# A change to a kernel

A Trainium2 kernel in raw Bass. Each change is traced through the code before it is run; then its result is given, and at the end why.

## The inputs

From the reference program:

~~~python
kernel_name = 'mk_adaln_ffn_d2_seqx_r4_0ea196'
~~~

The reference program's inputs, by name, type and shape:

~~~text
x: float32 [8, 512, 256]
itok_B_0_8: int32 [8]
itok_B_0_7: int32 [8]
L0_cond_W1: float32 [10, 256, 64]
L0_cond_b1: float32 [10, 64]
L0_cond_W2: float32 [10, 64, 256]
L0_cond_b2: float32 [10, 256]
L0_cond_gamma: float32 [10, 256]
L0_cond_beta: float32 [10, 256]
L0_ffn_W1: float32 [1024, 256]
L0_ffn_b1: float32 [1024]
L0_ffn_W2: float32 [256, 1024]
L0_ffn_b2: float32 [256]
L1_cond_weight: float32 [8, 256, 256]
L1_cond_bias: float32 [8, 256]
L1_ffn_w1: float32 [1024, 256]
L1_ffn_conv_w: float32 [1024, 1, 3]
L1_ffn_conv_b: float32 [1024]
L1_ffn_w2: float32 [256, 1024]
~~~

## The kernel

This version passes the check below. Parts that the changes do not touch are left out, as marked.

~~~python
from contextlib import ExitStack
import numpy as np
import concourse.bass as bass
from concourse import mybir
ALU = mybir.AluOpType
ACT = mybir.ActivationFunctionType
AX_X = mybir.AxisListType.X
F32 = mybir.dt.float32
F16 = mybir.dt.float16
BF16 = mybir.dt.bfloat16
I32 = mybir.dt.int32
P = 128
OFFSET = 1536.0
ROUND = float(3 << 22) + 0x6600
QMAX = 127.0
QEPS = 1e-5
LN_EPS = 1e-5
def build_program(nc, t):
    B, S, D = t["x"].shape
    H = t["w1a"].shape[1]
    A = t["cw1"].shape[2]
    L = t["cw1"].shape[0]
    NS = t["cwl1"].shape[0]
    KD = D // P
    KH = H // P
    TB = S // P
    PAIRS = B * TB // 2
    NW = float(H * D)
    assert TB == 4 and KD == 2 and KH == 8 and S == 512 and A == 64 and B % 2 == 0
    with ExitStack() as ctx:
        def sb(name, shape, dt=F32):
            return ctx.enter_context(nc.sbuf_tensor(name, shape, dt))
        def sem(name):
            return ctx.enter_context(nc.semaphore(name))
        def sems(name, n):
            return [sem(f"{name}{k}") for k in range(n)]
        def wait(eng, s, n):
            if isinstance(n, int) and n <= 0:
                return
            eng.wait_ge(s, n)
        psum = ctx.enter_context(nc.psum_tensor("banks", [P, 8, 512], F32))
        def bank(k, n=1):
            return psum[:, k, :] if n == 1 else psum[:, k:k + n, :]
        def bank16(k, dt):
            return psum[:, k, :].bitcast(dt)
        id32 = sb("id32", [P, P])
        id16 = sb("id16", [P, P], F16)
        idb = sb("idb", [P, P], BF16)
        ones = sb("ones", [P, P])
        nhalf = sb("nhalf", [P, 2])
        mask9 = sb("mask9", [9, 3])
        ids_sb = sb("ids_sb", [1, 2 * B], I32)
        raw_all = sb("raw_all", [P, 4, KD * H])
        raw = [raw_all[:, n, :] for n in range(4)]
        tern = [sb(f"tern{n}", [P, KD * H], BF16) for n in range(4)]
        wsum = sb("wsum", [P, 4])
        ws = sb("ws", [P, 4])
        thr = sb("thr", [P, 4])
        nthr = sb("nthr", [P, 4])
        iws = sb("iws", [P, 4])
        bias9b = sb("bias9b", [9, H], BF16)
        b2f = sb("b2f", [P, D])
        taps = sb("taps", [P, KH, 3])
        convb = sb("convb", [P, KH])
        w_up0 = tern[0][:, :].rearrange("p (k h) -> p k h", k=KD)
# ... lines 66 to 84 left out
        sz = sb("sz", [P, 2])
        qsz = [sb(f"qsz{k}", [P, 2]) for k in range(2)]
        dqz = [sb(f"dqz{k}", [P, 2]) for k in range(2)]
# ... lines 88 to 96 left out
        am1 = [sb(f"am1_{k}", [P, 1]) for k in range(2)]
        s1 = [sb(f"s1_{k}", [P, 1]) for k in range(2)]
        qs1 = [sb(f"qs1_{k}", [P, 1]) for k in range(2)]
        dq1 = [[sb(f"dq1_{r}_{k}", [P, 1]) for k in range(2)] for r in range(2)]
        r1 = [sb(f"r1_{k}", [P, H]) for k in range(2)]
        q1T = [sb(f"q1T{k}", [P, KH, P], BF16) for k in range(2)]
        xb = sb("xb", [P, PAIRS, 2, D])
        lowb = r1[0][:, :].bitcast(BF16)
        junk = r1[1][:, :].bitcast(BF16)
        x1 = [sb(f"x1_{k}", [P, 2, D]) for k in range(2)]
        BANK_AD, BANK_DN, BANK_QT, BANK_UP, BANK_T1 = 0, 1, 2, 3, 7
        s_const = sem("s_const")
        s_ident = sem("s_ident")
        s_hone = sem("s_hone")
        s_raw = sems("s_raw", 4)
        s_wsum = sem("s_wsum")
        s_wtot = sem("s_wtot")
        s_wsc = sem("s_wsc")
        s_low = sem("s_low")
        s_tern = sems("s_tern", 4)
        s_b9 = sem("s_b9")
        s_b9ready = sem("s_b9ready")
        s_ids = sem("s_ids")
        s_ldT = sem("s_ldT")
        s_ldx = sem("s_ldx")
# ... lines 122 to 136 left out
        s_dqz = sem("s_dqz")
# ... lines 138 to 144 left out
        s_am1 = sems("s_am1", 2)
        s_s1 = sems("s_s1", 2)
        s_qs1 = sems("s_qs1", 2)
# ... lines 148 to 152 left out
        s_xb = sem("s_xb")
        s_st1 = sems("s_st1", 2)
        s_dq1 = sems("s_dq1", 2)
        scratch = nc.dram_tensor("x_after_layer0", (B, P, TB, D), F32, kind="Internal").ap()
        xb_flat = xb[:, :, :, :].rearrange("p n a d -> p (n a d)")
        x2 = [sb(f"x2_{k}", [P, TB, D]) for k in range(2)]
        wl1 = [sb(f"wl1_{k}", [P, KD, D]) for k in range(2)]
        bl1 = [sb(f"bl1_{k}", [P, D]) for k in range(2)]
# ... lines 161 to 165 left out
        dqy = sb("dqy", [P, TB])
        ry = xb_flat[:, KH * S + TB * D:KH * S + 2 * TB * D].rearrange("p (t d) -> p t d", t=TB)
        yT = [sb(f"yT{k}", [P, KD, S], BF16) for k in range(2)]
        bias9 = [x[0:9].rearrange("p t d -> p (t d)") for x in (x2[0][:, :, :], x2[1][:, :, :])]
        part9 = [x[0:9, :, :].rearrange("p k d -> p (k d)").bitcast(BF16) for x in wl1]
        dqb = [sb(f"dqb{k}", [P, S]) for k in range(2)]
        up2 = xb_flat[:, 0:KH * S].rearrange("p (f s) -> p f s", f=KH)
        conv = [raw_all[:, 2 * k:2 * k + 2, :].rearrange("p a (f s) -> p (a f) s", s=S) for k in range(2)]
# ... lines 174 to 176 left out
        qs2 = [sb(f"qs2_{k}", [P, 1]) for k in range(2)]
        dq2 = [sb(f"dq2_{k}", [P, 1]) for k in range(TB)]
        xr = [sb(f"xr{k}", [P, TB, D]) for k in range(2)]
        bias9 += [x[0:9, :, :].rearrange("p t d -> p (t d)") for x in xr]
        tap2 = [sb(f"tap2_{k}", [P, 2, S]) for k in range(2)]
        o2 = [sb(f"o2_{k}", [P, D]) for k in range(2)]
        BANK_X, BANK_Y, BANK_U, BANK_C, BANK_T2, BANK_D2 = 0, 2, 3, 5, 7, 1
        KT = KH // 2
# ... lines 185 to 218 left out
        def in_slot(i, sp, lag, n):
            k = sp - lag
            if isinstance(i, int) and not 0 <= 2 * i + k < n:
                return None
            return 2 * i + k, k % 2, i + (k - k % 2) // 2
        def item(ap, n):
            return ap[bass.ds(n, 1)].squeeze(0)
        def run(slot, slot2, eng, between=None):
            slot(0, 0)
            if between:
                between()
            for k in range(1, 4):
                slot(k // 2, k % 2)
            with eng.Fori(2, B) as i:
                slot(i, 0)
                slot(i, 1)
            slot(B, 0)
            slot(B, 1)
            slot2(0, 0)
            slot(B + 1, 0)
            for k in range(1, 4):
                slot2(k // 2, k % 2)
            with eng.Fori(2, B // 2) as i:
                slot2(i, 0)
                slot2(i, 1)
            for k in range(B, B + 3):
                slot2(k // 2, k % 2)
# ... lines 246 to 252 left out
        def _(sp):
# ... lines 254 to 276 left out
            def slot(i, sp_):
                if not isinstance(i, int) or 0 <= i < B - 1:
                    if sp_ == 0:
                        load_adapter_in(i + 1)
                    else:
                        load_tokens(i + 1, 2 * i + 2)
                if (c := in_slot(i, sp_, 3, PAIRS)):
                    n, par, h = c
                    sp.wait_ge(s_x1[1], n + 1)
                    sp.dma_start(item(scratch, h)[:, 2 * par:2 * par + 2, :], x1[par][:, :, :]) \
                        .then_inc(s_st1[par], 16)
# ... lines 288 to 303 left out
            def slot2(i, sp_):
                if (a := in_slot(i, sp_, -1, B)):
                    load2(a)
                if (c := in_slot(i, sp_, 3, B)):
                    store2(c, 1)
                    store2(c, 2)
                    store2(c, 3)
                if (c := in_slot(i, sp_, 1, B)):
                    b, par, h = c
                    wait(sp, p_o[TB - 1], b - 1)
                    sp.dma_start(xr[par][:, :, :], item(scratch, b)).then_inc(p_ldr[par], 16)
                if (c := in_slot(i, sp_, 2, B)):
                    store2(c, 0)
# ... lines 317 to 326 left out
            load2((0, 0, 0))
            slot(B, 0)
            slot(B, 1)
            slot2(0, 0)
            slot(B + 1, 0)
            slot2(0, 1)
            slot2(1, 0)
            slot2(1, 1)
# ... lines 335 to 342 left out
        def _(act):
            names = ["w1a", "w2a", "w1b", "w2b"]
            act.dma_start(id32[:, :], t["ident"]).then_inc(s_const, 16)
            act.dma_start(mask9[:, :], t["mask9"]).then_inc(s_const, 16)
            act.dma_start(bias9[0][:, :], t["b1a"].to_broadcast([9, H])).then_inc(s_const, 16)
            act.dma_start(b2f[:, :], t["b2a"].to_broadcast([P, D])).then_inc(s_const, 16)
            act.dma_start(taps[:, :, :], t["taps"].rearrange("(k p) j -> p k j", p=P)).then_inc(s_const, 16)
            act.dma_start(convb[:, :], t["convb"]).then_inc(s_const, 16)
            for n in range(4):
                act.dma_start(raw[n].rearrange("p (k h) -> p k h", k=[KD, KH][n % 2]),
                              t[names[n]].rearrange("(k p) h -> p k h", p=P)).then_inc(s_raw[n], 16)
            for n in range(4):
                act.wait_ge(s_raw[n], 16)
                if n:
                    act.wait_ge(s_wsum, n)
                act.activation(junk, raw[n], ACT.Abs, accum_out=wsum[:, n:n + 1]).then_inc(s_wsum, 1)
            def slot(i, sp):
                a1, a2, b_, c_ = (in_slot(i, sp, lag, PAIRS) for lag in range(4))
                if a1 and sp == 0:
                    n, par, h = a1
                    act.wait_ge(s_hmm, h + 1)
                    act.wait_ge(s_ldT, 48 * (h + 1))
                    wait(act, s_admm, n)
                    act.activation(hT[0:A, :], bank(BANK_AD)[0:A, :], ACT.Relu, bias=cb1[:, 0:1]) \
                        .then_inc(s_relu, 1)
                if b_:
                    gelu(b_, 0)
                if c_:
                    untranspose(c_, 0)
                if a2:
                    n, par, h = a2
                    act.wait_ge(s_qsz, n + 1)
                    wait(act, s_zT, n)
                    for k in range(2):
                        ins = act.activation(rz[:, k, :], z[par][:, k, :], ACT.Copy, scale=qsz[par][:, k:k + 1],
                                             bias=ROUND)
                    ins.then_inc(s_rz, 1)
                if b_:
                    gelu(b_, 1)
                if c_:
                    untranspose(c_, 1)
                if a2:
                    act.wait_ge(s_zT, n + 1)
                    wait(act, s_up[1], n - 1)
                    act.activation(qT[par][:, :, :, :].rearrange("p a k c -> p (a k c)"),
                                   bank16(BANK_QT, F16)[:, 0:512], ACT.Copy, bias=-OFFSET)
                    act.activation(qcT[par][:, :, :].rearrange("p a c -> p (a c)"),
                                   bank16(BANK_QT, BF16)[0:9, 512:768], ACT.Copy).then_inc(s_qT, 1)
# ... lines 391 to 400 left out
                wait(act, s_dn[k], n)
                act.activation(q1T[k][:, :, :].rearrange("p k c -> p (k c)"),
                               bank16(BANK_T1, F16)[:, :], ACT.Copy, bias=-OFFSET).then_inc(s_q1T[k], 1)
            def slot2(i, sp):
                a_, b_, c_, d_ = (in_slot(i, sp, lag, B) for lag in range(4))
                def lead(k):
                    b, par, h = a_
                    act.wait_ge(p_xT[k], b + 1)
                    wait(act, p_lin[k], b)
                    act.activation(x2T[:, 2 * k:2 * k + 2, :, :].rearrange("p a k c -> p (a k c)"),
                                   bank(BANK_X), ACT.Copy).then_inc(p_xTe[k], 1)
# ... lines 412 to 433 left out
                def silu(k):
                    b, par, h = c_
                    act.wait_ge(p_cT[k], b + 1)
                    wait(act, p_r2[(k + 2) % TB], b + 1 if k >= 2 else b)
                    act.activation(g2[k % 2][:, :], bank(BANK_C, 2), ACT.Silu).then_inc(p_silu[k], 1)
                def round2(c, k):
                    b, par, h = c
                    act.wait_ge(p_qs2[k], b + 1)
                    wait(act, p_t2[(k + 2) % TB], b + 1 if k >= 2 else b)
                    act.activation(r2[k % 2][:, :], g2[k % 2][:, :], ACT.Copy, scale=qs2[k % 2][:, 0:1],
                                   bias=ROUND).then_inc(p_r2[k], 1)
# ... lines 445 to 447 left out
                    wait(act, p_dn[(k + 2) % TB], b + 1 if k >= 2 else b)
                    act.activation(q2T[k % 2][:, :, :].rearrange("p k c -> p (k c)"),
                                   bank16(BANK_T2, F16)[:, :], ACT.Copy, bias=-OFFSET).then_inc(p_q2T[k], 1)
                for q in range(4):
                    one, two = c_ if q >= 1 else d_, c_ if q >= 2 else d_
                    if a_ and q == 0:
                        lead(0)
# ... lines 455 to 465 left out
                        silu(q)
                    if one and q != 3:
                        round2(one, (q - 1) % TB)
            run(slot, slot2, act)
        @block.gpsimd
        def _(pool):
            def pwait(s, n):
                if isinstance(n, int) and n <= 0:
                    return
                pool.wait_ge(s, n)
                if not isinstance(n, int):
                    pool.nop(nofuse=True)
            pool.memset(ones[:, :], 1.0).then_inc(s_ident, 1)
            pool.memset(nhalf[:, :], -0.5).then_inc(s_ident, 1)
            pool.wait_ge(s_const, 96)
            pool.tensor_copy(id16[:, :], id32[:, :])
            pool.tensor_copy(idb[:, :], id32[:, :]).then_inc(s_ident, 1)
            pool.wait_ge(s_ident, 3)
            def slot(i, sp):
                a1, a2, b_, c_ = (in_slot(i, sp, lag, PAIRS) for lag in range(4))
                if a2:
                    n, par, h = a2
                    wait(pool, s_zT, n)
                    pwait(s_qsz, n + 1)
                    q = qsz[par]
                    pool.tensor_copy(qshi[:, :], q[:, :]).then_inc(s_split[0], 1)
                    pool.wait_ge(s_split[0], n + 1)
                    pool.tensor_tensor(qsr1[:, :], q[:, :], qshi[:, :], ALU.subtract).then_inc(s_split[1], 1)
                    pool.tensor_copy(qc[:, :, 0, :], qshi[:, :].unsqueeze(2).to_broadcast([P, 2, 3]))
                    pwait(s_split[1], n + 1)
                    pool.tensor_copy(qsmid[:, :], qsr1[:, :]).then_inc(s_split[2], 1)
                    pool.wait_ge(s_split[2], n + 1)
                    pool.tensor_tensor(qsr2[:, :], qsr1[:, :], qsmid[:, :], ALU.subtract).then_inc(s_split[3], 1)
                    pool.tensor_copy(qc[:, :, 1, :], qsmid[:, :].unsqueeze(2).to_broadcast([P, 2, 3]))
                    pwait(s_split[3], n + 1)
                    pool.tensor_copy(qc[:, :, 2, :], qsr2[:, :].unsqueeze(2).to_broadcast([P, 2, 3])) \
                        .then_inc(s_qc, 1)
                if b_:
                    round1(b_, 0)
                if a1:
                    n, par, h = a1
                    pwait(s_mv, n + 1)
                    pool.tensor_scalar(vare[:, :], mv[:, :, 1], LN_EPS, 1.0, ALU.add, ALU.mult).then_inc(s_vare, 1)
                    pool.wait_ge(s_vare, n + 1)
                    pool.tensor_tensor(rstd[:, :], vare[:, :], nhalf[:, :], ALU.pow).then_inc(s_rstd, 1)
                    pwait(s_ldx, 16 * (h + 1))
                    pool.tensor_tensor(xb[:, bass.ds(n, 1), :, :].squeeze(1), xtok[:, 2 * par:2 * par + 2, :],
                                       b2f[:, :].unsqueeze(1).to_broadcast([P, 2, D]), ALU.add).then_inc(s_xb, 1)
                if b_:
                    round1(b_, 1)
# ... lines 516 to 518 left out
                pwait(s_qs1[k], n + 1)
                pool.tensor_scalar(r1[k][:, :], g1[k][:, :], qs1[k][:, 0:1], ROUND, ALU.mult, ALU.add) \
                    .then_inc(s_r1[k], 1)
            def slot2(i, sp):
                a_, b_, c_, d_ = (in_slot(i, sp, lag, B) for lag in range(4))
                def round_y(k):
                    b, par, h = a_
                    wait(pool, p_yT, b)
                    pwait(p_qsy, b + 1)
                    for j in (2 * k, 2 * k + 1):
                        ins = pool.tensor_scalar(ry[:, j, :], y[:, j, :], qsy[:, j:j + 1], ROUND, ALU.mult, ALU.add)
                    ins.then_inc(p_ry[k], 1)
                def middle_tap(q):
                    b, par, h = b_
                    c = conv[par]
                    wait(pool, p_cT[TB - 1], b - 1)
                    pwait(p_a[q], b + 1)
                    for f in (2 * q, 2 * q + 1):
                        ins = pool.tensor_scalar(c[:, f, :], up2[:, f, :], taps[:, f, 1:2],
                                                 convb[:, f:f + 1], ALU.mult, ALU.add)
                    ins.then_inc(p_tap[q], 1)
                    pool.wait_ge(p_tap2[q], b + 1)
                    pool.wait_ge(p_tap[q], b + 1)
                    pool.tensor_tensor(c[:, 2 * q:2 * q + 2, 0:S - 1], c[:, 2 * q:2 * q + 2, 0:S - 1],
                                       tap2[q % 2][:, :, 1:S], ALU.add).then_inc(p_sum[q], 1)
                def round2(k):
                    b, par, h = c_
                    wait(pool, p_t2[(k + 2) % TB], b + 1 if k >= 2 else b)
                    pwait(p_qs2[k], b + 1)
                    pool.tensor_scalar(r2[k % 2][:, :], g2[k % 2][:, :], qs2[k % 2][:, 0:1], ROUND,
                                       ALU.mult, ALU.add).then_inc(p_r2[k], 1)
                for q in range(4):
                    if a_ and q == 2:
                        round_y(0)
                        round_y(1)
                    if b_:
                        middle_tap(q)
                    if c_ and q == 3:
                        round2(q - 1)
            run(slot, slot2, pool)
        @block.vector
        def _(dve):
            dve.memset(hT[A:A + 1, :], 1.0).then_inc(s_hone, 1)
            def ternary(n):
                dve.wait_ge(s_wtot, n + 1)
                dve.tensor_scalar(ws[:, n:n + 1], psum[:, BANK_T1, n:n + 1], 1.0 / NW, QEPS, ALU.mult, ALU.max) \
                    .then_inc(s_wsc, 1)
                dve.wait_ge(s_wsc, 2 * n + 1)
                dve.tensor_scalar(thr[:, n:n + 1], ws[:, n:n + 1], 0.5, None, ALU.mult)
                dve.tensor_scalar(nthr[:, n:n + 1], ws[:, n:n + 1], -0.5, None, ALU.mult)
                dve.reciprocal(iws[:, n:n + 1], ws[:, n:n + 1]).then_inc(s_wsc, 1)
                dve.wait_ge(s_wsc, 2 * n + 2)
                dve.wait_ge(s_raw[n], 16)
                dve.tensor_scalar(lowb, raw[n], nthr[:, n:n + 1], None, ALU.is_lt).then_inc(s_low, 1)
                dve.wait_ge(s_low, n + 1)
                dve.scalar_tensor_tensor(out=tern[n][:, :], in0=raw[n], scalar=thr[:, n:n + 1],
                                         in1=lowb, op0=ALU.is_gt, op1=ALU.subtract).then_inc(s_tern[n], 1)
            def bias_parts():
                n = [0]
                def done(ins):
                    n[0] += 1
                    ins.then_inc(s_b9, 1)
                    dve.wait_ge(s_b9, n[0])
                dve.wait_ge(s_const, 96)
                full, rest, part, rest2 = bias9
                hi, mid = part9
                out9 = bias9b[:, :]
                done(dve.tensor_scalar(part, full, iws[0:9, 0:1], None, ALU.mult))
                done(dve.tensor_copy(hi, part))
                done(dve.tensor_tensor(rest, part, hi, ALU.subtract))
                done(dve.tensor_copy(mid, rest))
                done(dve.tensor_tensor(rest2, rest, mid, ALU.subtract))
                done(dve.tensor_scalar(full, hi, mask9[:, 0:1], None, ALU.mult))
                done(dve.scalar_tensor_tensor(out=part, in0=mid, scalar=mask9[:, 1:2], in1=full,
                                              op0=ALU.mult, op1=ALU.add))
                dve.scalar_tensor_tensor(out=out9, in0=rest2, scalar=mask9[:, 2:3], in1=part,
                                         op0=ALU.mult, op1=ALU.add).then_inc(s_b9ready, 1)
            def quant_scale(am, s, qs, sem_am, sem_s, sem_qs, n):
                dve.wait_ge(sem_am, n)
                dve.tensor_scalar(s, am, QEPS, 1.0 / QMAX, ALU.max, ALU.mult).then_inc(sem_s, 1)
                dve.wait_ge(sem_s, n)
                dve.reciprocal(qs, s).then_inc(sem_qs, 1)
            def slot(i, sp):
                a1, a2, b_, c_ = (in_slot(i, sp, lag, PAIRS) for lag in range(4))
                if b_:
                    absmax1(b_, 0)
                if a1:
                    n, par, h = a1
                    dve.wait_ge(s_admm, n + 1)
                    dve.wait_ge(s_ldx, 16 * (h + 1))
                    dve.tensor_tensor(xx[:, :, :], xtok[:, 2 * par:2 * par + 2, :],
                                      bank(BANK_AD).rearrange("p (a d) -> p a d", a=2), ALU.add).then_inc(s_xx, 1)
                    dve.wait_ge(s_xx, n + 1)
                    dve.bn_stats(stats[:, 0, :], xx[:, 0, :])
                    dve.bn_stats(stats[:, 1, :], xx[:, 1, :]).then_inc(s_stats, 1)
                    dve.wait_ge(s_stats, n + 1)
                    dve.nop(nofuse=True)
                    dve.bn_aggr(mv[:, 0, :], stats[:, 0, :])
                    dve.bn_aggr(mv[:, 1, :], stats[:, 1, :]).then_inc(s_mv, 1)
                if c_:
                    final1(c_, 0)
                if b_:
                    absmax1(b_, 1)
                if a1:
                    dve.wait_ge(s_mv, n + 1)
                    dve.wait_ge(s_ldgb, 32 * (h + 1))
                    for k in range(2):
                        ins = dve.scalar_tensor_tensor(out=zg[:, k, :], in0=xx[:, k, :], scalar=mv[:, k, 0:1],
                                                       in1=gam[:, :], op0=ALU.subtract, op1=ALU.mult)
                    ins.then_inc(s_zg, 1)
                    dve.wait_ge(s_zg, n + 1)
                    dve.wait_ge(s_rstd, n + 1)
                    wait(dve, s_rz, n - 1)
                    for k in range(2):
                        ins = dve.scalar_tensor_tensor(out=z[par][:, k, :], in0=zg[:, k, :],
                                                       scalar=rstd[:, k:k + 1], in1=bet[:, :],
                                                       op0=ALU.mult, op1=ALU.add)
                    ins.then_inc(s_z, 1)
                if c_:
                    final1(c_, 1)
                if a1:
                    dve.wait_ge(s_z, n + 1)
                    dve.tensor_reduce(amz[:, :], z[par][:, :, :], AX_X, ALU.max, apply_absolute_value=True) \
                        .then_inc(s_amz, 1)
                    wait(dve, s_qc, n - 1)
                    wait(dve, s_gelu[1], n - 1)
                    quant_scale(amz[:, :], sz[:, :], qsz[par][:, :], s_amz, s_sz, s_qsz, n + 1)
                    dve.tensor_scalar(dqz[par][:, :], sz[:, :], ws[:, 0:1], None, ALU.mult).then_inc(s_dqz, 1)
            def absmax1(b_, k):
                n, par, h = b_
                dve.wait_ge(s_gelu[k], n + 1)
                dve.tensor_reduce(am1[k][:, :], g1[k][:, :], AX_X, ALU.max, apply_absolute_value=True) \
                    .then_inc(s_am1[k], 1)
                wait(dve, s_r1[k], n)
                quant_scale(am1[k][:, :], s1[k][:, :], qs1[k][:, :], s_am1[k], s_s1[k], s_qs1[k], n + 1)
                dve.tensor_scalar(dq1[par][k][:, :], s1[k][:, :], ws[:, 1:2], None, ALU.mult) \
                    .then_inc(s_dq1[k], 1)
            def final1(c_, k):
                n, par, h = c_
                dve.wait_ge(s_dn[k], n + 1)
                dve.wait_ge(s_xb, n + 1)
                wait(dve, s_st1[par], 16 * h)
                dve.wait_ge(s_dq1[k], n + 1)
                dve.scalar_tensor_tensor(out=x1[par][:, k, :], in0=bank(BANK_DN)[:, k * D:(k + 1) * D],
                                         scalar=dq1[par][k][:, 0:1], in1=xb[:, bass.ds(n, 1), k, :].squeeze(1),
                                         op0=ALU.mult, op1=ALU.add).then_inc(s_x1[k], 1)
            def slot2(i, sp):
                a_, b_, c_, d_ = (in_slot(i, sp, lag, B) for lag in range(4))
                def linear(k):
                    b, par, h = a_
                    dve.wait_ge(p_lin[k], b + 1)
                    dve.wait_ge(p_ldw[par], 32 * (h + 1))
                    wait(dve, p_ry[k], b)
                    dve.tensor_tensor(y[:, 2 * k:2 * k + 2, :], bank(BANK_Y).rearrange("p (a d) -> p a d", a=2),
                                      bl1[par][:, :].unsqueeze(1).to_broadcast([P, 2, D]), ALU.add) \
                        .then_inc(p_y[k], 1)
# ... lines 675 to 682 left out
                def dequant(q):
                    b, par, h = b_
                    dve.wait_ge(p_up[q], b + 1)
                    dve.wait_ge(p_bce, b + 1)
                    dve.tensor_tensor(up2[:, 2 * q:2 * q + 2, :], bank(BANK_U, 2),
                                      dqb[par][:, :].unsqueeze(1).to_broadcast([P, 2, S]), ALU.mult) \
                        .then_inc(p_a[q], 1)
# ... lines 690 to 716 left out
                    dve.scalar_tensor_tensor(out=o2[k % 2][:, :], in0=bank(BANK_D2)[:, (k % 2) * D:(k % 2 + 1) * D],
                                             scalar=dq2[k][:, 0:1], in1=xr[par][:, k, :],
                                             op0=ALU.mult, op1=ALU.add).then_inc(p_o[k], 1)
                for q in range(4):
                    if b_:
                        dequant(q)
                    one, three = c_ if q >= 1 else d_, c_ if q >= 3 else d_
# ... lines 724 to 732 left out
                    if a_ and q == 1:
                        linear(1)
                        scale_y()
            def other_weights():
                ternary(2)
                ternary(3)
            ternary(0)
            bias_parts()
            ternary(1)
            run(slot, slot2, dve, other_weights)
        @block.tensor
        def _(pe):
            pe.wait_ge(s_ident, 3)
            def weight_total(n):
                pe.wait_ge(s_wsum, n + 1)
                wait(pe, s_wsc, 2 * n - 1)
                pe.matmul(psum[:, BANK_T1, n:n + 1], ones[:, :], wsum[:, n:n + 1], start=True, stop=True) \
                    .then_inc(s_wtot, 1)
# ... lines 751 to 810 left out
            def slot(i, sp):
                a1, a2, b_, c_ = (in_slot(i, sp, lag, PAIRS) for lag in range(4))
                if a1 and sp == 0:
                    adapter_in(a1)
                if b_:
                    if isinstance(i, int) and (i, sp) == (1, 0):
                        pe.wait_ge(s_tern[0], 1)
                        pe.wait_ge(s_b9ready, 1)
                    up1(b_, 0)
                if c_:
                    if isinstance(i, int) and (i, sp) == (1, 1):
                        pe.wait_ge(s_tern[1], 1)
                        pe.wait_ge(s_wsc, 7)
                    transpose1(c_, 0)
                if a1:
                    adapter_out(a1)
                if b_:
                    up1(b_, 1)
                if c_:
                    down1(c_, 0)
                    transpose1(c_, 1)
                if a2:
                    transpose_z(a2)
                if c_:
                    down1(c_, 1)
            def other_totals():
                weight_total(2)
                weight_total(3)
            def slot2(i, sp):
                a_, b_, c_, d_ = (in_slot(i, sp, lag, B) for lag in range(4))
                def transpose_x(k):
                    b, par, h = a_
# ... lines 843 to 853 left out
                def linear(k):
                    b, par, h = a_
                    pe.wait_ge(p_xTe[k], b + 1)
                    pe.wait_ge(p_ldw[par], 32 * (h + 1))
                    if k == 0:
                        wait(pe, p_yTe, b)
                    else:
                        pe.wait_ge(p_y[0], b + 1)
                    for a in range(2):
                        for j in range(KD):
                            ins = pe.matmul(bank(BANK_Y)[:, a * D:(a + 1) * D], x2T[:, 2 * k + a, j, :],
                                            wl1[par][:, j, :], start=(j == 0), stop=(j == KD - 1))
                    ins.then_inc(p_lin[k], 1)
# ... lines 867 to 929 left out
                        ins = pe.matmul(bank(BANK_D2)[:, (k % 2) * D:(k % 2 + 1) * D], q2T[k % 2][:, f, :],
                                        w_dn1[:, f, :], start=(f == 0), stop=(f == KH - 1))
                    ins.then_inc(p_dn[k], 1)
                if isinstance(i, int) and (i, sp) == (0, 0):
                    pe.wait_ge(s_xx, PAIRS)
                    pe.wait_ge(s_qT, PAIRS)
                    pe.wait_ge(s_tern[3], 1)
                if isinstance(i, int) and (i, sp) == (0, 1):
                    pe.wait_ge(s_x1[1], PAIRS)
                for q in range(4):
                    two = c_ if q >= 2 else d_
                    coming = b_ if q < 3 else a_
                    if a_ and q == 0:
# ... lines 943 to 958 left out
                    if coming and q:
                        if isinstance(i, int) and (i, sp, q) == (0, 0, 3):
                            pe.wait_ge(s_gelu[1], PAIRS)
                        up(coming, (q + 1) % TB)
                    if two:
                        down2(two, (q - 2) % TB)
            weight_total(0)
            weight_total(1)
            pe.wait_ge(s_hone, 1)
            run(slot, slot2, pe, other_totals)
def kernel(x, itok_B_0_8, itok_B_0_7, L0_cond_W1, L0_cond_b1, L0_cond_W2, L0_cond_b2, L0_cond_gamma,
           L0_cond_beta, L0_ffn_W1, L0_ffn_b1, L0_ffn_W2, L0_ffn_b2, L1_cond_weight, L1_cond_bias,
           L1_ffn_w1, L1_ffn_conv_w, L1_ffn_conv_b, L1_ffn_w2):
    import concourse.bacc as bacc
    from concourse.bass_utils import run_bass_kernel_spmd
    def lay(a):
        return np.ascontiguousarray(a)
    x = np.asarray(x)
    B, S, D = x.shape
    arrays = {
# ... lines 979 to 986 left out
        "gamma": lay(L0_cond_gamma),
        "beta": lay(L0_cond_beta),
        "w1a": lay(np.asarray(L0_ffn_W1).T),
        "b1a": lay(np.asarray(L0_ffn_b1)[None, :]),
        "w2a": lay(np.asarray(L0_ffn_W2).T),
        "b2a": lay(np.asarray(L0_ffn_b2)[None, :]),
        "cwl1": lay(np.asarray(L1_cond_weight).transpose(0, 2, 1)),
# ... lines 994 to 996 left out
        "convb": lay(np.asarray(L1_ffn_conv_b).reshape(-1, P).T),
        "w2b": lay(np.asarray(L1_ffn_w2).T),
        "ident": np.eye(P, dtype=np.float32),
        "mask9": lay(np.tile(np.eye(3, dtype=np.float32), (3, 1))),
    }
    nc = bacc.Bacc("TRN2", target_bir_lowering=False, num_devices=1)
    t = {}
    for name, a in arrays.items():
        t[name] = nc.dram_tensor(f"in_{name}", a.shape, mybir.dt.from_np(a.dtype), kind="ExternalInput").ap()
    t["out"] = nc.dram_tensor("out_y", (B, S, D), F32, kind="ExternalOutput").ap()
# ... lines 1007 to 1010 left out
~~~

## The check

Each version is built for the chip and then run in the instruction-level simulator with its race detector on. The run must end, and the outputs must be finite and agree with the reference within bounds. A version can fail by a data race, a semaphore race, a deadlock, NaN or inf, wrong values, a read of memory that it has not written, or a refusal by the build. The simulator fills memory that was never written with NaN and refuses most reads of bytes that still belong to an earlier tile. The race detector takes semaphore waits and drains, with what follows from them, as order. Queue order serves between TensorE's matmuls and transposes, except in the row-tile case below; on another engine it does not order a compute instruction's write after an earlier compute instruction's read, whatever the distance. It also counts as data races, when nothing orders them, two engines on one PSUM bank and 32-partition quadrant, reads included; two matmuls from different row tiles of one tiling mode into one bank and quadrant; and two Pool instructions in which different Q7 cores both read or both write the same 16 partitions, the cores being counted from each operand's start partition. A wait on an engine's compute instruction covers its earlier compute instructions. Most reads of SBUF or PSUM bytes last written under another tensor's name are refused, padding included.

## Change 1, to the kernel above

~~~diff
--- before.py
+++ after.py
@@ -48,7 +48,6 @@
         idb = sb("idb", [P, P], BF16)
         ones = sb("ones", [P, P])
         nhalf = sb("nhalf", [P, 2])
-        mask9 = sb("mask9", [9, 3])
         ids_sb = sb("ids_sb", [1, 2 * B], I32)
         raw_all = sb("raw_all", [P, 4, KD * H])
         raw = [raw_all[:, n, :] for n in range(4)]
@@ -59,6 +58,9 @@
         nthr = sb("nthr", [P, 4])
         iws = sb("iws", [P, 4])
         bias9b = sb("bias9b", [9, H], BF16)
+        b1c = sb("b1c", [P, KH])
+        b1rest = [sb(f"b1rest{k}", [P, KH]) for k in range(3)]
+        b1parts = sb("b1parts", [P, 3, KH], BF16)
         b2f = sb("b2f", [P, D])
         taps = sb("taps", [P, KH, 3])
         convb = sb("convb", [P, KH])
@@ -101,7 +103,7 @@
         r1 = [sb(f"r1_{k}", [P, H]) for k in range(2)]
         q1T = [sb(f"q1T{k}", [P, KH, P], BF16) for k in range(2)]
         xb = sb("xb", [P, PAIRS, 2, D])
-        lowb = r1[0][:, :].bitcast(BF16)
+        lowb = xb[:, 0:2, :, :].rearrange("p n a d -> p (n a d)").bitcast(BF16)
         junk = r1[1][:, :].bitcast(BF16)
         x1 = [sb(f"x1_{k}", [P, 2, D]) for k in range(2)]
         BANK_AD, BANK_DN, BANK_QT, BANK_UP, BANK_T1 = 0, 1, 2, 3, 7
@@ -114,8 +116,9 @@
         s_wsc = sem("s_wsc")
         s_low = sem("s_low")
         s_tern = sems("s_tern", 4)
+        s_b1 = sem("s_b1")
+        s_b1dram = sem("s_b1dram")
         s_b9 = sem("s_b9")
-        s_b9ready = sem("s_b9ready")
         s_ids = sem("s_ids")
         s_ldT = sem("s_ldT")
         s_ldx = sem("s_ldx")
@@ -154,6 +157,7 @@
         s_st1 = sems("s_st1", 2)
         s_dq1 = sems("s_dq1", 2)
         scratch = nc.dram_tensor("x_after_layer0", (B, P, TB, D), F32, kind="Internal").ap()
+        b1_scratch = nc.dram_tensor("b1_parts", (3, P, KH), BF16, kind="Internal").ap()
         xb_flat = xb[:, :, :, :].rearrange("p n a d -> p (n a d)")
         x2 = [sb(f"x2_{k}", [P, TB, D]) for k in range(2)]
         wl1 = [sb(f"wl1_{k}", [P, KD, D]) for k in range(2)]
@@ -166,8 +170,6 @@
         dqy = sb("dqy", [P, TB])
         ry = xb_flat[:, KH * S + TB * D:KH * S + 2 * TB * D].rearrange("p (t d) -> p t d", t=TB)
         yT = [sb(f"yT{k}", [P, KD, S], BF16) for k in range(2)]
-        bias9 = [x[0:9].rearrange("p t d -> p (t d)") for x in (x2[0][:, :, :], x2[1][:, :, :])]
-        part9 = [x[0:9, :, :].rearrange("p k d -> p (k d)").bitcast(BF16) for x in wl1]
         dqb = [sb(f"dqb{k}", [P, S]) for k in range(2)]
         up2 = xb_flat[:, 0:KH * S].rearrange("p (f s) -> p f s", f=KH)
         conv = [raw_all[:, 2 * k:2 * k + 2, :].rearrange("p a (f s) -> p (a f) s", s=S) for k in range(2)]
@@ -177,7 +179,6 @@
         qs2 = [sb(f"qs2_{k}", [P, 1]) for k in range(2)]
         dq2 = [sb(f"dq2_{k}", [P, 1]) for k in range(TB)]
         xr = [sb(f"xr{k}", [P, TB, D]) for k in range(2)]
-        bias9 += [x[0:9, :, :].rearrange("p t d -> p (t d)") for x in xr]
         tap2 = [sb(f"tap2_{k}", [P, 2, S]) for k in range(2)]
         o2 = [sb(f"o2_{k}", [P, D]) for k in range(2)]
         BANK_X, BANK_Y, BANK_U, BANK_C, BANK_T2, BANK_D2 = 0, 2, 3, 5, 7, 1
@@ -223,19 +224,20 @@
             return 2 * i + k, k % 2, i + (k - k % 2) // 2
         def item(ap, n):
             return ap[bass.ds(n, 1)].squeeze(0)
-        def run(slot, slot2, eng, between=None):
-            slot(0, 0)
-            if between:
-                between()
-            for k in range(1, 4):
+        def run(slot, slot2, eng, after=()):
+            for k in range(4):
                 slot(k // 2, k % 2)
+                if k in after:
+                    after[k]()
             with eng.Fori(2, B) as i:
                 slot(i, 0)
                 slot(i, 1)
-            slot(B, 0)
-            slot(B, 1)
-            slot2(0, 0)
-            slot(B + 1, 0)
+            for k in range(3):
+                slot(B + k // 2, k % 2)
+                if 2 * B + k in after:
+                    after[2 * B + k]()
+                slot2(0, 0, (k,))
+            slot2(0, 0, (3,))
             for k in range(1, 4):
                 slot2(k // 2, k % 2)
             with eng.Fori(2, B // 2) as i:
@@ -327,8 +329,8 @@
             load2((0, 0, 0))
             slot(B, 0)
             slot(B, 1)
+            slot(B + 1, 0)
             slot2(0, 0)
-            slot(B + 1, 0)
             slot2(0, 1)
             slot2(1, 0)
             slot2(1, 1)
@@ -343,19 +345,26 @@
         def _(act):
             names = ["w1a", "w2a", "w1b", "w2b"]
             act.dma_start(id32[:, :], t["ident"]).then_inc(s_const, 16)
-            act.dma_start(mask9[:, :], t["mask9"]).then_inc(s_const, 16)
-            act.dma_start(bias9[0][:, :], t["b1a"].to_broadcast([9, H])).then_inc(s_const, 16)
+            act.dma_start(b1c[:, :], t["b1a"]).then_inc(s_const, 16)
             act.dma_start(b2f[:, :], t["b2a"].to_broadcast([P, D])).then_inc(s_const, 16)
             act.dma_start(taps[:, :, :], t["taps"].rearrange("(k p) j -> p k j", p=P)).then_inc(s_const, 16)
             act.dma_start(convb[:, :], t["convb"]).then_inc(s_const, 16)
             for n in range(4):
                 act.dma_start(raw[n].rearrange("p (k h) -> p k h", k=[KD, KH][n % 2]),
                               t[names[n]].rearrange("(k p) h -> p k h", p=P)).then_inc(s_raw[n], 16)
-            for n in range(4):
-                act.wait_ge(s_raw[n], 16)
-                if n:
-                    act.wait_ge(s_wsum, n)
-                act.activation(junk, raw[n], ACT.Abs, accum_out=wsum[:, n:n + 1]).then_inc(s_wsum, 1)
+            def sums(first):
+                for n in (first, first + 1):
+                    act.wait_ge(s_raw[n], 16)
+                    if n:
+                        act.wait_ge(s_wsum, n)
+                    act.activation(junk, raw[n], ACT.Abs, accum_out=wsum[:, n:n + 1]).then_inc(s_wsum, 1)
+            def bias_rows():
+                act.wait_ge(s_b1, 6)
+                act.dma_start(b1_scratch.rearrange("j p k -> p j k"), b1parts[:, :, :]).then_inc(s_b1dram, 16)
+                act.wait_ge(s_b1dram, 16)
+                for i in range(3):
+                    act.dma_start(bias9b[3 * i:3 * i + 3, :], b1_scratch.rearrange("j p k -> j (p k)")) \
+                        .then_inc(s_b9, 16)
             def slot(i, sp):
                 a1, a2, b_, c_ = (in_slot(i, sp, lag, PAIRS) for lag in range(4))
                 if a1 and sp == 0:
@@ -401,7 +410,7 @@
                 wait(act, s_dn[k], n)
                 act.activation(q1T[k][:, :, :].rearrange("p k c -> p (k c)"),
                                bank16(BANK_T1, F16)[:, :], ACT.Copy, bias=-OFFSET).then_inc(s_q1T[k], 1)
-            def slot2(i, sp):
+            def slot2(i, sp, quarters=(0, 1, 2, 3)):
                 a_, b_, c_, d_ = (in_slot(i, sp, lag, B) for lag in range(4))
                 def lead(k):
                     b, par, h = a_
@@ -448,7 +457,7 @@
                     wait(act, p_dn[(k + 2) % TB], b + 1 if k >= 2 else b)
                     act.activation(q2T[k % 2][:, :, :].rearrange("p k c -> p (k c)"),
                                    bank16(BANK_T2, F16)[:, :], ACT.Copy, bias=-OFFSET).then_inc(p_q2T[k], 1)
-                for q in range(4):
+                for q in quarters:
                     one, two = c_ if q >= 1 else d_, c_ if q >= 2 else d_
                     if a_ and q == 0:
                         lead(0)
@@ -466,7 +475,11 @@
                         silu(q)
                     if one and q != 3:
                         round2(one, (q - 1) % TB)
-            run(slot, slot2, act)
+            def first_sums():
+                sums(0)
+                sums(2)
+                bias_rows()
+            run(slot, slot2, act, {0: first_sums})
         @block.gpsimd
         def _(pool):
             def pwait(s, n):
@@ -477,7 +490,7 @@
                     pool.nop(nofuse=True)
             pool.memset(ones[:, :], 1.0).then_inc(s_ident, 1)
             pool.memset(nhalf[:, :], -0.5).then_inc(s_ident, 1)
-            pool.wait_ge(s_const, 96)
+            pool.wait_ge(s_const, 80)
             pool.tensor_copy(id16[:, :], id32[:, :])
             pool.tensor_copy(idb[:, :], id32[:, :]).then_inc(s_ident, 1)
             pool.wait_ge(s_ident, 3)
@@ -519,7 +532,7 @@
                 pwait(s_qs1[k], n + 1)
                 pool.tensor_scalar(r1[k][:, :], g1[k][:, :], qs1[k][:, 0:1], ROUND, ALU.mult, ALU.add) \
                     .then_inc(s_r1[k], 1)
-            def slot2(i, sp):
+            def slot2(i, sp, quarters=(0, 1, 2, 3)):
                 a_, b_, c_, d_ = (in_slot(i, sp, lag, B) for lag in range(4))
                 def round_y(k):
                     b, par, h = a_
@@ -547,7 +560,7 @@
                     pwait(p_qs2[k], b + 1)
                     pool.tensor_scalar(r2[k % 2][:, :], g2[k % 2][:, :], qs2[k % 2][:, 0:1], ROUND,
                                        ALU.mult, ALU.add).then_inc(p_r2[k], 1)
-                for q in range(4):
+                for q in quarters:
                     if a_ and q == 2:
                         round_y(0)
                         round_y(1)
@@ -559,7 +572,7 @@
         @block.vector
         def _(dve):
             dve.memset(hT[A:A + 1, :], 1.0).then_inc(s_hone, 1)
-            def ternary(n):
+            def weight_scale(n):
                 dve.wait_ge(s_wtot, n + 1)
                 dve.tensor_scalar(ws[:, n:n + 1], psum[:, BANK_T1, n:n + 1], 1.0 / NW, QEPS, ALU.mult, ALU.max) \
                     .then_inc(s_wsc, 1)
@@ -567,6 +580,7 @@
                 dve.tensor_scalar(thr[:, n:n + 1], ws[:, n:n + 1], 0.5, None, ALU.mult)
                 dve.tensor_scalar(nthr[:, n:n + 1], ws[:, n:n + 1], -0.5, None, ALU.mult)
                 dve.reciprocal(iws[:, n:n + 1], ws[:, n:n + 1]).then_inc(s_wsc, 1)
+            def ternary(n):
                 dve.wait_ge(s_wsc, 2 * n + 2)
                 dve.wait_ge(s_raw[n], 16)
                 dve.tensor_scalar(lowb, raw[n], nthr[:, n:n + 1], None, ALU.is_lt).then_inc(s_low, 1)
@@ -577,22 +591,18 @@
                 n = [0]
                 def done(ins):
                     n[0] += 1
-                    ins.then_inc(s_b9, 1)
-                    dve.wait_ge(s_b9, n[0])
-                dve.wait_ge(s_const, 96)
-                full, rest, part, rest2 = bias9
-                hi, mid = part9
-                out9 = bias9b[:, :]
-                done(dve.tensor_scalar(part, full, iws[0:9, 0:1], None, ALU.mult))
-                done(dve.tensor_copy(hi, part))
-                done(dve.tensor_tensor(rest, part, hi, ALU.subtract))
+                    ins.then_inc(s_b1, 1)
+                    dve.wait_ge(s_b1, n[0])
+                dve.wait_ge(s_wsc, 2)
+                dve.wait_ge(s_const, 80)
+                full, rest, rest2 = (x[:, :] for x in b1rest)
+                hi, mid, low = (b1parts[:, j, :] for j in range(3))
+                done(dve.tensor_scalar(full, b1c[:, :], iws[:, 0:1], None, ALU.mult))
+                done(dve.tensor_copy(hi, full))
+                done(dve.tensor_tensor(rest, full, hi, ALU.subtract))
                 done(dve.tensor_copy(mid, rest))
                 done(dve.tensor_tensor(rest2, rest, mid, ALU.subtract))
-                done(dve.tensor_scalar(full, hi, mask9[:, 0:1], None, ALU.mult))
-                done(dve.scalar_tensor_tensor(out=part, in0=mid, scalar=mask9[:, 1:2], in1=full,
-                                              op0=ALU.mult, op1=ALU.add))
-                dve.scalar_tensor_tensor(out=out9, in0=rest2, scalar=mask9[:, 2:3], in1=part,
-                                         op0=ALU.mult, op1=ALU.add).then_inc(s_b9ready, 1)
+                dve.tensor_copy(low, rest2).then_inc(s_b1, 1)
             def quant_scale(am, s, qs, sem_am, sem_s, sem_qs, n):
                 dve.wait_ge(sem_am, n)
                 dve.tensor_scalar(s, am, QEPS, 1.0 / QMAX, ALU.max, ALU.mult).then_inc(sem_s, 1)
@@ -608,9 +618,15 @@
                     dve.wait_ge(s_ldx, 16 * (h + 1))
                     dve.tensor_tensor(xx[:, :, :], xtok[:, 2 * par:2 * par + 2, :],
                                       bank(BANK_AD).rearrange("p (a d) -> p a d", a=2), ALU.add).then_inc(s_xx, 1)
+                if b_:
+                    scale1(b_, 0)
+                if a1:
                     dve.wait_ge(s_xx, n + 1)
                     dve.bn_stats(stats[:, 0, :], xx[:, 0, :])
                     dve.bn_stats(stats[:, 1, :], xx[:, 1, :]).then_inc(s_stats, 1)
+                if b_:
+                    inverse1(b_, 0)
+                if a1:
                     dve.wait_ge(s_stats, n + 1)
                     dve.nop(nofuse=True)
                     dve.bn_aggr(mv[:, 0, :], stats[:, 0, :])
@@ -626,6 +642,9 @@
                         ins = dve.scalar_tensor_tensor(out=zg[:, k, :], in0=xx[:, k, :], scalar=mv[:, k, 0:1],
                                                        in1=gam[:, :], op0=ALU.subtract, op1=ALU.mult)
                     ins.then_inc(s_zg, 1)
+                if b_:
+                    scale1(b_, 1)
+                if a1:
                     dve.wait_ge(s_zg, n + 1)
                     dve.wait_ge(s_rstd, n + 1)
                     wait(dve, s_rz, n - 1)
@@ -634,23 +653,37 @@
                                                        scalar=rstd[:, k:k + 1], in1=bet[:, :],
                                                        op0=ALU.mult, op1=ALU.add)
                     ins.then_inc(s_z, 1)
-                if c_:
-                    final1(c_, 1)
+                if b_:
+                    inverse1(b_, 1)
                 if a1:
                     dve.wait_ge(s_z, n + 1)
                     dve.tensor_reduce(amz[:, :], z[par][:, :, :], AX_X, ALU.max, apply_absolute_value=True) \
                         .then_inc(s_amz, 1)
+                if c_:
+                    final1(c_, 1)
+                if a1:
                     wait(dve, s_qc, n - 1)
                     wait(dve, s_gelu[1], n - 1)
                     quant_scale(amz[:, :], sz[:, :], qsz[par][:, :], s_amz, s_sz, s_qsz, n + 1)
-                    dve.tensor_scalar(dqz[par][:, :], sz[:, :], ws[:, 0:1], None, ALU.mult).then_inc(s_dqz, 1)
+                    if not isinstance(i, int) or (i, sp) != (0, 0):
+                        output_scale(par)
+            def output_scale(par):
+                dve.tensor_scalar(dqz[par][:, :], sz[:, :], ws[:, 0:1], None, ALU.mult).then_inc(s_dqz, 1)
             def absmax1(b_, k):
                 n, par, h = b_
                 dve.wait_ge(s_gelu[k], n + 1)
                 dve.tensor_reduce(am1[k][:, :], g1[k][:, :], AX_X, ALU.max, apply_absolute_value=True) \
                     .then_inc(s_am1[k], 1)
+            def scale1(b_, k):
+                n, par, h = b_
+                dve.wait_ge(s_am1[k], n + 1)
+                dve.tensor_scalar(s1[k][:, :], am1[k][:, :], QEPS, 1.0 / QMAX, ALU.max, ALU.mult) \
+                    .then_inc(s_s1[k], 1)
+            def inverse1(b_, k):
+                n, par, h = b_
                 wait(dve, s_r1[k], n)
-                quant_scale(am1[k][:, :], s1[k][:, :], qs1[k][:, :], s_am1[k], s_s1[k], s_qs1[k], n + 1)
+                dve.wait_ge(s_s1[k], n + 1)
+                dve.reciprocal(qs1[k][:, :], s1[k][:, :]).then_inc(s_qs1[k], 1)
                 dve.tensor_scalar(dq1[par][k][:, :], s1[k][:, :], ws[:, 1:2], None, ALU.mult) \
                     .then_inc(s_dq1[k], 1)
             def final1(c_, k):
@@ -662,7 +695,7 @@
                 dve.scalar_tensor_tensor(out=x1[par][:, k, :], in0=bank(BANK_DN)[:, k * D:(k + 1) * D],
                                          scalar=dq1[par][k][:, 0:1], in1=xb[:, bass.ds(n, 1), k, :].squeeze(1),
                                          op0=ALU.mult, op1=ALU.add).then_inc(s_x1[k], 1)
-            def slot2(i, sp):
+            def slot2(i, sp, quarters=(0, 1, 2, 3)):
                 a_, b_, c_, d_ = (in_slot(i, sp, lag, B) for lag in range(4))
                 def linear(k):
                     b, par, h = a_
@@ -717,7 +750,7 @@
                     dve.scalar_tensor_tensor(out=o2[k % 2][:, :], in0=bank(BANK_D2)[:, (k % 2) * D:(k % 2 + 1) * D],
                                              scalar=dq2[k][:, 0:1], in1=xr[par][:, k, :],
                                              op0=ALU.mult, op1=ALU.add).then_inc(p_o[k], 1)
-                for q in range(4):
+                for q in quarters:
                     if b_:
                         dequant(q)
                     one, three = c_ if q >= 1 else d_, c_ if q >= 3 else d_
@@ -733,13 +766,18 @@
                     if a_ and q == 1:
                         linear(1)
                         scale_y()
-            def other_weights():
-                ternary(2)
-                ternary(3)
-            ternary(0)
-            bias_parts()
-            ternary(1)
-            run(slot, slot2, dve, other_weights)
+            def first_layer_weights():
+                weight_scale(0)
+                bias_parts()
+                output_scale(0)
+                ternary(0)
+                weight_scale(1)
+                ternary(1)
+            def other_scales():
+                weight_scale(2)
+                weight_scale(3)
+            run(slot, slot2, dve, {0: first_layer_weights, 1: other_scales,
+                                   2 * B: lambda: ternary(2), 2 * B + 1: lambda: ternary(3)})
         @block.tensor
         def _(pe):
             pe.wait_ge(s_ident, 3)
@@ -815,7 +853,7 @@
                 if b_:
                     if isinstance(i, int) and (i, sp) == (1, 0):
                         pe.wait_ge(s_tern[0], 1)
-                        pe.wait_ge(s_b9ready, 1)
+                        pe.wait_ge(s_b9, 48)
                     up1(b_, 0)
                 if c_:
                     if isinstance(i, int) and (i, sp) == (1, 1):
@@ -833,10 +871,10 @@
                     transpose_z(a2)
                 if c_:
                     down1(c_, 1)
-            def other_totals():
-                weight_total(2)
-                weight_total(3)
-            def slot2(i, sp):
+            def totals(first):
+                weight_total(first)
+                weight_total(first + 1)
+            def slot2(i, sp, quarters=(0, 1, 2, 3)):
                 a_, b_, c_, d_ = (in_slot(i, sp, lag, B) for lag in range(4))
                 def transpose_x(k):
                     b, par, h = a_
@@ -936,7 +974,7 @@
                     pe.wait_ge(s_tern[3], 1)
                 if isinstance(i, int) and (i, sp) == (0, 1):
                     pe.wait_ge(s_x1[1], PAIRS)
-                for q in range(4):
+                for q in quarters:
                     two = c_ if q >= 2 else d_
                     coming = b_ if q < 3 else a_
                     if a_ and q == 0:
@@ -962,10 +1000,8 @@
                         up(coming, (q + 1) % TB)
                     if two:
                         down2(two, (q - 2) % TB)
-            weight_total(0)
-            weight_total(1)
             pe.wait_ge(s_hone, 1)
-            run(slot, slot2, pe, other_totals)
+            run(slot, slot2, pe, {0: lambda: totals(0), 1: lambda: totals(2)})
 def kernel(x, itok_B_0_8, itok_B_0_7, L0_cond_W1, L0_cond_b1, L0_cond_W2, L0_cond_b2, L0_cond_gamma,
            L0_cond_beta, L0_ffn_W1, L0_ffn_b1, L0_ffn_W2, L0_ffn_b2, L1_cond_weight, L1_cond_bias,
            L1_ffn_w1, L1_ffn_conv_w, L1_ffn_conv_b, L1_ffn_w2):
@@ -987,7 +1023,7 @@
         "gamma": lay(L0_cond_gamma),
         "beta": lay(L0_cond_beta),
         "w1a": lay(np.asarray(L0_ffn_W1).T),
-        "b1a": lay(np.asarray(L0_ffn_b1)[None, :]),
+        "b1a": lay(np.asarray(L0_ffn_b1).reshape(P, -1)),
         "w2a": lay(np.asarray(L0_ffn_W2).T),
         "b2a": lay(np.asarray(L0_ffn_b2)[None, :]),
         "cwl1": lay(np.asarray(L1_cond_weight).transpose(0, 2, 1)),
@@ -997,7 +1033,6 @@
         "convb": lay(np.asarray(L1_ffn_conv_b).reshape(-1, P).T),
         "w2b": lay(np.asarray(L1_ffn_w2).T),
         "ident": np.eye(P, dtype=np.float32),
-        "mask9": lay(np.tile(np.eye(3, dtype=np.float32), (3, 1))),
     }
     nc = bacc.Bacc("TRN2", target_bir_lowering=False, num_devices=1)
     t = {}
~~~

### Trace

1. The hunks in order.
 - `mask9` is dropped. `b1c`, `b1rest`, `b1parts` are added (about 176 bytes a partition).
 - `lowb` moves from `r1[0]` to `xb[:, 0:2, :, :]`.
 - `s_b9ready` is dropped; `s_b1` and `s_b1dram` are added; `s_b9` is kept with new counts.
 - The DRAM tensor `b1_scratch` (3, P, KH) BF16 is added; the `bias9`/`part9` aliases go.
 - `run` takes a dict `after` and weaves `slot2(0, 0, (k,))` between the last three slots. SP moves `slot(B + 1, 0)` before `slot2(0, 0)`.
 - ACT: five constant DMAs; `sums` and `bias_rows` run after `slot(0, 0)`.
 - Pool: `s_const` 80; `quarters`.
 - DVE: `ternary` is split into `weight_scale` and `ternary`; `bias_parts` is rewritten; `quant_scale` for layer 0's second product is split into `scale1`/`inverse1`; `final1(c_, 1)` and `output_scale` move; weights run at steps 0, 1, 2B, 2B+1.
 - PE: waits `s_b9` at 48; totals come after slots 0 and 1; `quarters`.
 - Host: `b1a` is reshaped to (P, KH); `mask9` is removed.

2. Constants. Five DMAs remain on `s_const` (ident, b1a, b2a, taps, convb), 16 each, giving 80. Pool and `bias_parts` both wait for 80, the full count, so no partial count is met. Closed by `pool.wait_ge(s_const, 80)` and `dve.wait_ge(s_const, 80)`.

3. Bias path. Does every byte have a writer before its read? `full` reads `b1c` (loaded) and `iws[:, 0:1]`, after `dve.wait_ge(s_wsc, 2)`. Five `done` calls and the last copy take `s_b1` to 6. ACT waits for 6 and stores `b1parts` to `b1_scratch` as (p, j, k). It then waits `s_b1dram` at 16, the full count, and issues three loads into rows 0–2, 3–5, 6–8 of `bias9b`. Their total is 48, and PE waits for 48. Element h = p*8 + k matches `reshape(P, -1)` on the host. Row 3i + j holds part j, which is what the mask formed: row r took part r mod 3. Closed by `pe.wait_ge(s_b9, 48)`.

4. The size of the new `lowb`. `xb[:, 0:2]` is 2*2*256 = 1024 fp32, or 2048 bf16, and `raw[n]` has KD*H = 2048 elements. The shape fits.

5. Who else touches pairs 0 and 1 of `xb` while `lowb` is in use? Pool writes `xb[:, bass.ds(n, 1), :, :]` under `if a1`, with lag 0. At `slot(0, 0)` n = 0, so Pool writes pair 0. This is the first half of the new `lowb`. The Pool order is: `pwait(s_mv, 1)`, vare, rstd with `.then_inc(s_rstd, 1)`, `pwait(s_ldx, 16)`, then the `xb` add with `.then_inc(s_xb, 1)`.

 DVE in `slot(0, 0)`: xx, stats, mv, zg, `dve.wait_ge(s_rstd, 1)`, z, amz, `quant_scale`. Then `first_layer_weights`: `weight_scale(0)`, `bias_parts`, `output_scale(0)`, `ternary(0)`. The last writes `lowb` and so pair 0.

6. Is the Pool write ordered before that DVE write? The wait on `s_rstd` covers Pool's rstd and what precedes it; the `xb` add comes after it. The only DVE wait on `s_xb` is in `final1`, first run with lag 3 at `slot(1, 1)`. `wait(dve, s_qc, n - 1)` with n = 0 emits nothing.

 The waits in `first_layer_weights` before `ternary(0)` writes `lowb` are `s_wtot`, `s_wsc`, `s_const`, `s_b1` and `s_raw[0]`. `s_wtot` comes from PE's `weight_total`, which waits on `s_wsum`. ACT raises that in `sums` after its `slot(0, 0)`, whose printed waits are `s_hmm`, `s_ldT` and `s_admm`. Those belong to the adapter input. `adapter_in` and `adapter_out` are left out, but nothing printed gives them a dependence on `s_xb`.

7. Is the reverse order present? Pool in `slot(0, 0)` waits on `s_mv` at 1 and `s_ldx`, both before `first_layer_weights`. So neither direction is ordered: Pool's write of pair 0 and DVE's `ternary(0)` write of `lowb` are concurrent. Semaphores are the only order between engines; the Trainium skill's overview says engines run in parallel and synchronize only through semaphores.

 The values are lost too. `final1` for n = 0 reads `xb` pair 0 as the residual, and if Pool writes first, as its shorter chain suggests, the comparison bits replace it.

8. Pair 1. Pool writes it at `slot(0, 1)` after `s_mv` reaches 2. DVE raises that in its own `slot(0, 1)`, behind `ternary(1)`. Pair 1 is ordered. `ternary(2)` and `ternary(3)` at steps 2B and 2B+1 use `lowb` after `final1` of the early pairs, whose reads are covered by DVE's later waits on `s_am1[k]` in `scale1` and whose `s_xb` waits cover Pool's writes; only pair 0 is at fault.

9. The woven tail. PE's `slot2(0, 0, (0,))` comes after `slot(B, 0)` and still runs `pe.wait_ge(s_tern[3], 1)` before its quarters. DVE raises `s_tern[3]` in `ternary(3)`, keyed 2B+1, after `slot(B, 1)`. In that slot c_ is pair 2B-2, and `final1` waits `s_dn[0]` at 2B-1. PE calls `down1` for pair 2B-2 in its own `slot(B, 1)`, behind the wait on `s_tern[3]`. The body of `down1` is left out, but `s_dn` names its result. PE then waits on DVE and DVE on PE: a hang at the end of the first layer.

10. Split scales. `scale1(b_, k)` overwrites `s1[k]`, read earlier by `inverse1`'s reciprocal and dq1 product on the same engine. `final1` has waited `s_dq1[k]` for older items: in `slot(1, 1)` b_ is n = 1, and `scale1(b_, 0)` precedes `final1(c_, 0)` of n = 0. The order comes from `absmax1`'s wait on `s_gelu[k]`, whose body is left out, so no fault is claimed here.

11. Weighing. Two faults follow. The hang of step 9 stands at the tail of the first layer. The unordered pair of writes in steps 5–7 stands in the very first slot, on printed lines, on every schedule, and its accesses execute long before the tail. The race detector should therefore report Pool's `xb` write against DVE's `lowb` write first. The forecast is a data race, with the deadlock behind it.

Verdict before the run: it fails with a data race (chance of passing: 3 in 100).

### Result

The version failed with a data race.

~~~text
RaceCondition: Single-core race (core 0)
WRITE(xb) without proper synchronization with prior op WRITE(xb) which is Pool instruction #12, but this WRITE is only synchronized with Pool instructions through #11.
Prior Instruction I-1148 :  PL TensorTensor wait:S[s_ldx]>=16 out=[dt.float32@xb_set:[[8192, 128], [1, 512]]] in=[dt.float32@xtok_set:[[1024, 128], [1, 512]], dt.float32@b2f_set:[[256, 128], [0, 2], [1, 256]]] op=AluOpType.add  update:S[s_xb]++1
Current Instruction I-1641 : DVE TensorScalarPtr wait:S[s_raw0]>=16 out=[dt.bfloat16@xb_set:[[16384, 128], [1, 2048]]] in=[dt.float32@raw_all_set:[[8192, 128], [1, 2048]], dt.float32@nthr_set:[[4, 128], [1, 1]]] op0=AluOpType.is_lt reverse0=False op1=AluOpType.bypass reverse1=False apply_transpose=False is_tensor_scalar_addr=False is_scalar_tensor_tensor=False is_tensor_tensor_scan=False negate_second_output=False  update:S[s_low]++1
~~~

## Trying a fix

Steps 5–7: Pool's #12, I-1148, adds pair 0 of `xb`; DVE's I-1641, `ternary(0)`, covers Pool only through #11. An `s_xb` wait would still lose pair 0, so `lowb` needs pairs 1–2, which `s_mv` orders. Step 9's hang needs PE's `s_tern[3]` wait beside `up`.

~~~diff
--- before.py
+++ after.py
@@ -104,5 +104,5 @@
         q1T = [sb(f"q1T{k}", [P, KH, P], BF16) for k in range(2)]
         xb = sb("xb", [P, PAIRS, 2, D])
-        lowb = xb[:, 0:2, :, :].rearrange("p n a d -> p (n a d)").bitcast(BF16)
+        lowb = xb[:, 1:3, :, :].rearrange("p n a d -> p (n a d)").bitcast(BF16)
         junk = r1[1][:, :].bitcast(BF16)
         x1 = [sb(f"x1_{k}", [P, 2, D]) for k in range(2)]
@@ -972,5 +972,4 @@
                     pe.wait_ge(s_xx, PAIRS)
                     pe.wait_ge(s_qT, PAIRS)
-                    pe.wait_ge(s_tern[3], 1)
                 if isinstance(i, int) and (i, sp) == (0, 1):
                     pe.wait_ge(s_x1[1], PAIRS)
@@ -998,4 +997,5 @@
                         if isinstance(i, int) and (i, sp, q) == (0, 0, 3):
                             pe.wait_ge(s_gelu[1], PAIRS)
+                            pe.wait_ge(s_tern[3], 1)
                         up(coming, (q + 1) % TB)
                     if two:
~~~

Pool writes pairs 1 and 2 only after `s_mv` reaches 2 and 3, behind `ternary(1)`; their `final1` reads end long before `ternary(2)`. At quarter 3 PE has issued every first-layer `down1`, so DVE can reach `ternary(3)`, and `s_tern[3]` still precedes `up` and the `up2` writes over `lowb`. The left-out quarter bodies may hide another wait cycle or bank conflict in the woven tail; passing is somewhat more likely than not. Chance of passing: 66 in 100.

The patched version passed the check.

The passing run confirms that the race report is gone and the tail ends; it was not run on a chip. The patch cures the first fault, since `lowb` avoids pair 0. The hang was never seen, and no run tested the two moves apart. Calling the place beside `up` needed overstates it, since quarter 1 also comes after PE's `slot(B, 1)`. Calling pairs 1–2 needed overstates it too, since Pool writes pairs 2 and 3 behind `ternary(1)` as well. Whether the first `up` itself needs `ternary(3)` is not shown, because the weights it reads are left out; its wait also orders the `up2` writes after the reads of `lowb`.

## Why change 1 failed

The check's rule decides it: a wait on an engine's compute instruction covers that instruction and the engine's earlier compute instructions, never a later one, and DVE and Pool share no queue. Before the change `lowb` lay in `r1[0]`, whose next writer, Pool's `round1`, waits on `s_qs1`, which DVE raises after its ternary work.

A chip could give wrong results: the Trainium skill's overview says engines synchronize only through semaphores. If Pool's add lands between the two ternary instructions, weights are wrong.

The trace in hindsight. The forecast was right, and steps 5 to 7 decided it. Step 10 is false in "The order comes from `absmax1`'s wait on `s_gelu[k]`": `scale1` prints `dve.wait_ge(s_am1[k], n + 1)`, and that reduce was queued after the previous item's dq1 product, so the wait covers both earlier reads of `s1[k]` under the check's rule.

Step 9's hang was not run, since the race stopped the first run. It rests partly on the left-out `down1`, but the printed order supports it: PE waits for `s_tern[3]` before its `slot(B, 1)`, and DVE raises it after its own. The patched version lacks it, because that wait now stands in quarter 3, after `slot(B + 1, 0)`. Step 6 leans on the left-out `adapter_in` and `adapter_out`; the message settles that they add no order.

To carry over. When a scratch alias is moved onto another buffer and its use is shifted later in the schedule, list every engine's reads and writes of the new host before and after that use. Check that the order, from a wait or what follows from one, covers the access itself, not merely an earlier instruction on the same engine, and that the scratch overwrites no value still to be read.
